# A change to a kernel

A Trainium2 kernel in raw Bass. Each change is traced through the code before it is run; then its result is given, and at the end why.

## The inputs

From the reference program:

~~~python
kernel_name = 'mk_vit_tower_d1_tok_img512_r4_b5b8f3'
~~~

The reference program's inputs, by name, type and shape:

~~~text
x: float32 [64, 112, 112, 3]
L0_tok_conv_w: float32 [16, 16, 15, 128]
L0_tok_conv_b: float32 [128]
L0_tok_gamma: float32 [128]
L0_tok_beta: float32 [128]
L0_tok_dense_w: float32 [128, 128]
L0_tok_dense_b: float32 [128]
L0_attn_gamma: float32 [128]
L0_attn_w_qkv: float32 [128, 1536]
L0_attn_w_out: float32 [512, 128]
L0_ffn_Wg: float32 [128, 8]
L0_ffn_W1: float32 [8, 128, 512]
L0_ffn_b1: float32 [8, 512]
L0_ffn_W2: float32 [8, 512, 128]
L0_ffn_b2: float32 [8, 128]
~~~

## The kernel

This version passes the check below. Parts that the changes do not touch are left out, as marked.

~~~python
from contextlib import ExitStack
import numpy as np
import concourse.bass as bass
from concourse import mybir
F32 = mybir.dt.float32
F32R = mybir.dt.float32r
F16 = mybir.dt.float16
ALU = mybir.AluOpType
ACT = mybir.ActivationFunctionType
AX_X = mybir.AxisListType.X
D = 128
N = 49
IMAGES = 64
GROUPS = 8
GI = IMAGES // GROUPS
T = GI * N
TOKENS = IMAGES * N
PATCH, SIDE, CH = 16, 7, 3
K_CONV = 960
KC = 8
# ... lines 21 to 23 left out
PAIRS = 4
HD = 64
QT = T // 4
# ... lines 27 to 29 left out
TAB = 64
# ... lines 31 to 36 left out
def vit_tower(nc, patches, shifted_w, vectors, dense_w, w_qkv, w_out, w_gate, w1, w2, consts, out):
    with ExitStack() as ctx:
        def sem(name):
            return ctx.enter_context(nc.semaphore(name))
        def sb(name, shape, dt=F32, scope=ctx):
            return scope.enter_context(nc.sbuf_tensor(name, shape, dt))
        psum = ctx.enter_context(nc.psum_tensor("psum", [128, 8, 512], F32))
# ... lines 44 to 59 left out
        wv_hi = sb("wv_hi", [128, 4 * D], F32R, two)
        wv_lo = sb("wv_lo", [128, 4 * D], F32R, two)
# ... lines 62 to 65 left out
        with ExitStack() as own:
# ... lines 67 to 186 left out
            def _(dve):
# ... lines 188 to 192 left out
                for c in range(PARTS):
# ... lines 194 to 207 left out
                    nc.vector.tensor_tensor(here, here, mean.unsqueeze(2).broadcast_to([KP, PC, D]), ALU.subtract).then_inc(conv_ready, 1)
                dve.wait_ge(small_in, 48)
                nc.vector.tensor_scalar(dense_g[:, :], dense_raw[:, :], vec[:, V_GAMMA:V_GAMMA + 1], None, ALU.mult).then_inc(wprep, 1)
                dve.wait_ge(wprep, 1)
                nc.vector.tensor_reduce(dense_mean[:, :], dense_g[:, :], AX_X, ALU.add).then_inc(wprep, 1)
                dve.wait_ge(wprep, 2)
                nc.vector.tensor_scalar(dense_mean[:, :], dense_mean[:, :], 1.0 / D, None, ALU.mult).then_inc(wprep, 1)
                dve.wait_ge(wprep, 3)
                nc.vector.tensor_scalar(dense_c[:, :], dense_g[:, :], dense_mean[:, 0:1], None, ALU.subtract).then_inc(dense_ready, 1)
# ... lines 217 to 223 left out
                nc.vector.tensor_reduce(b2_sum, vec[:, V_B2:V_B2 + EXPERTS], AX_X, ALU.add).then_inc(wprep, 1)
                dve.wait_ge(wprep, 6)
                nc.vector.tensor_scalar(b2_sum, b2_sum, 2.0, None, ALU.mult).then_inc(wprep, 1)
                def scale1(g):
# ... lines 228 to 231 left out
                    nc.vector.tensor_tensor(y_normed[:, :], y[:, :], rstd1[:, :], ALU.mult).then_inc(y_normed_done, 1)
                def scale2(g):
# ... lines 234 to 238 left out
                    nc.vector.scalar_tensor_tensor(out=normed[:, bass.ds(g * T, T)], in0=CENTRED, scalar=dense_bc[:, 0:1],
                                                   in1=rstd2[:, :], op0=ALU.add, op1=ALU.mult).then_inc(normed_done, 1)
# ... lines 241 to 255 left out
            def _(pool):
                pool.wait_ge(qkv_in, 16)
                pool.wait_ge(small_in, 48)
                nc.gpsimd.tensor_scalar(qkv_raw, qkv_raw, vec[:, V_ATTNG:V_ATTNG + 1], None, ALU.mult).then_inc(qkv_steps, 1)
                pool.wait_ge(qkv_hi_done, 2)
                nc.gpsimd.tensor_tensor(wv_lo[:, :], qkv_raw[:, 8 * D:12 * D], wv_hi[:, :].bitcast(F32), ALU.subtract).then_inc(qkv_steps, 1)
                nc.gpsimd.tensor_tensor(wqk_lo[:, 0, :], qkv_raw[:, 0:8 * D], wqk_hi[:, 0, :].bitcast(F32), ALU.subtract).then_inc(qkv_steps, 1)
                with pool.Fori(0, GROUPS) as i:
                    pool.wait_ge(w1_hi_done, i + 1)
                    here = bass.ds(i * W1_PART, W1_PART)
                    nc.gpsimd.tensor_tensor(w1_lo[:, here], w1_raw[:, here], w1_hi[:, here].bitcast(F32), ALU.subtract).then_inc(qkv_steps, 1)
            @block.tensor
            def _(pe):
                def conv(g, first, last):
                    if first == 0 and not (isinstance(g, int) and g == 0):
                        pe.wait_ge(y_out, 2 * g)
                    for c in range(first, last):
# ... lines 273 to 276 left out
                        mm = pe.matmul(Y, conv_w[:, c, :], patch[:, c, :], start=(c == 0), stop=(c == KC - 1))
                        if c % PC == PC - 1:
                            mm.then_inc(conv_done, 1)
                def variance1(g):
                    pe.wait_ge(y_out, 2 * g + 1)
                    if not (isinstance(g, int) and g == 0):
                        pe.wait_ge(log1_done, g)
                    pe.matmul(VAR1, ones_mean[:, :], square[:, :], start=True, stop=True).then_inc(var1_done, 1)
                def dense(g):
                    pe.wait_ge(y_normed_done, g + 1)
                    if not (isinstance(g, int) and g == 0):
                        pe.wait_ge(normed_done, g)
                    pe.matmul(CENTRED, dense_c[:, :], y_normed[:, :], start=True, stop=True).then_inc(dense_done, 1)
                    if not (isinstance(g, int) and g == 0):
                        pe.wait_ge(residual_done, g)
                    pe.matmul(PLAIN, dense_g[:, :], y_normed[:, :], start=True, stop=True).then_inc(dense_done, 1)
                def variance2(g):
                    pe.wait_ge(square2_done, g + 1)
                    if not (isinstance(g, int) and g == 0):
# ... lines 296 to 304 left out
                with pe.Fori(1, GROUPS) as g:
# ... lines 306 to 311 left out
                variance1(GROUPS - 1)
                dense(GROUPS - 1)
                variance2(GROUPS - 1)
        with ExitStack() as own:
            x_hi = sb("x_hi", [128, T], F32R, own)
            x_lo = sb("x_lo", [128, T], F32R, own)
            xv_hi = sb("xv_hi", [128, GI, TAB], F32R, own)
            xv_lo = sb("xv_lo", [128, GI, TAB], F32R, own)
            term = sb("term", [128, 4, T], F32, own)
            q_sum = sb("q_sum", [128, 2, T], F32, own)
            k_sum = sb("k_sum", [128, 2, T], F32, own)
            q_hi = sb("q_hi", [128, PAIRS, T], F16, own)
# ... lines 324 to 340 stand in the diff
            ratio = sb("ratio", [QT, 4], F32, own)
# ... lines 342 to 360 stand in the diff
            prob_lo_done = sem("prob_lo_done")
            den_done = sem("den_done")
            pv_done = sem("pv_done")
            log_den_done = sem("log_den_done")
            inv_done = sem("inv_done")
            heads_done = sem("heads_done")
            attn_done = sem("attn_done")
            h1_done = sem("h1_done")
            centre_done = sem("centre_done")
            square3_done = sem("square3_done")
            var3_done = sem("var3_done")
            log3_done = sem("log3_done")
# ... lines 373 to 442 stand in the diff
                        qs = slice(b * N, b * N + N)
                        pe.matmul(to, k_hi[:, j, b, :], q_hi[:, j, qs], start=False, stop=False)
# ... lines 445 to 471 stand in the diff
                    mm.then_inc(attn_done, 1)
                def centre_h(g):
                    pe.wait_ge(h1_done, g + 1)
                    pe.matmul(psum[:, X1, 0:T], centre, residual[:, bass.ds(g * T, T)], start=True, stop=True).then_inc(centre_done, 1)
                def variance3(g):
                    pe.wait_ge(square3_done, g + 1)
                    pe.matmul(psum[:, X0, 0:T], ones_mean[:, :], square3[:, :], start=True, stop=True).then_inc(var3_done, 1)
                def router(g):
                    pe.wait_ge(ffn_x_done, g + 1)
                    for t in range(4):
                        mm = pe.matmul(psum[0:QT, X0, 8 * t:8 * t + 8], ffn_x[:, t * QT:t * QT + QT], wg_sb[:, :], start=True, stop=True)
                    mm.then_inc(router_done, 1)
                def spread(g):
# ... lines 485 to 539 stand in the diff
                    for h in range(2):
# ... lines 541 to 580 stand in the diff
                def router_ratio(g):
                    act.wait_ge(small_done, 4 * g + 1)
                    nc.scalar.activation(ratio[:, :], gap[:, :], ACT.Exp).then_inc(ratio_done, 1)
                def keep_scales(g):
# ... lines 585 to 630 stand in the diff
                    nc.vector.tensor_tensor(x_lo[:, 0:T], here, x_hi[:, 0:T].bitcast(F32), ALU.subtract).then_inc(x_lo_done, 1)
# ... lines 632 to 674 stand in the diff
                    nc.vector.tensor_tensor(here, psum[:, X0, 0:T], here, ALU.add).then_inc(h1_done, 1)
                def norm_ffn(g):
                    dve.wait_ge(rstd3_done, g + 1)
                    nc.vector.tensor_tensor(ffn_x[:, :], psum[:, X1, 0:T], rstd3[:, :], ALU.mult).then_inc(ffn_x_done, 1)
                def router_top(g):
# ... lines 680 to 687 stand in the diff
                    dve.wait_ge(ratio_done, g + 1)
                    nc.vector.tensor_scalar(den2[:, :], ratio[:, :], 1.0, None, ALU.add).then_inc(small_done, 1)
                    dve.wait_ge(small_done, 4 * g + 2)
                    nc.vector.reciprocal(weight[:, 0, :], den2[:, :]).then_inc(small_done, 1)
                    dve.wait_ge(small_done, 4 * g + 3)
                    nc.vector.tensor_tensor(weight[:, 1, :], weight[:, 0, :], ratio[:, :], ALU.mult).then_inc(small_done, 1)
                    dve.wait_ge(small_done, 4 * g + 4)
# ... lines 695 to 754 stand in the diff
                    pool.wait_ge(rope_done, 2 * n + 2)
                    pool.wait_ge(qk_hi_done, 3 * n + 1)
                    nc.gpsimd.tensor_tensor(q_lo[:, j, :], q_sum[:, j % 2, :], q_hi[:, j, :], ALU.subtract).then_inc(qk_lo_done, 1)
                    for h in range(2):
                        rows = slice(TAB * h, TAB * h + TAB)
                        pool.wait_ge(qk_hi_done, 3 * n + 2 + h)
                        if h:
                            pool.wait_ge(qk_lo_done, 3 * n + 2)
                        nc.gpsimd.tensor_tensor(k_lo[rows, j, :, TAB * h:TAB * h + N],
                                                k_sum[rows, j % 2, :].rearrange("p (b n) -> p b n", b=GI),
                                                k_hi[rows, j, :, TAB * h:TAB * h + N], ALU.subtract).then_inc(qk_lo_done, 1)
# ... lines 766 to 795 stand in the diff
            LEAD = 4
            f_hi = sb("f_hi", [128, TOKENS], F32R, own)
            f_lo = sb("f_lo", [128, TOKENS], F32R, own)
# ... lines 799 to 817 left out
            def _(pe):
                def up(g, c):
# ... lines 820 to 822 left out
                    if not (isinstance(g, int) and n < DEPTH):
                        pe.wait_ge(scaled_done, n - DEPTH + 1)
                    xs = bass.ds(g * T, T)
                    to = psum[:, c % DEPTH, 0:T]
                    ws = slice(c * D, c * D + D)
                    pe.matmul(to, w1_hi[:, ws], f_hi[:, xs], start=True, stop=False)
                    pe.matmul(to, w1_hi[:, ws], f_lo[:, xs], start=False, stop=False)
                    pe.matmul(to, w1_lo[:, ws], f_hi[:, xs], start=False, stop=True).then_inc(up_done, 1)
                def down(g, c):
                    pe.wait_ge(hidden_done, FC * g + c + 1)
                    if isinstance(g, int) and g == 0 and c % (FC // W2_PARTS) == 0:
                        pe.wait_ge(w2_in[c // (FC // W2_PARTS)], 16)
                    if c == 0 and not (isinstance(g, int) and g == 0):
                        pe.wait_ge(result_done, g)
                    pe.matmul(psum[:, SUM, 0:T], w2_sb[:, c, :], hidden[:, c % DEPTH, :],
# ... lines 838 to 854 left out
            def _(dve):
                def split(g):
# ... lines 857 to 859 left out
                    nc.vector.tensor_tensor(f_lo[:, here], normed[:, here], f_hi[:, here].bitcast(F32), ALU.subtract).then_inc(f_split, 1)
                def scale(g, c):
# ... lines 862 to 865 left out
                    nc.vector.tensor_tensor(scaled[:, c % DEPTH, :].rearrange("p (i t) -> p i t", i=2),
                                            psum[:, c % DEPTH, 0:T].unsqueeze(1).broadcast_to([128, 2, T]),
                                            scales[:, bass.ds(g, 1), :].rearrange("p a (i t) -> p (a i) t", i=2),
                                            ALU.mult).then_inc(scaled_done, 1)
# ... lines 870 to 887 left out
                last = GROUPS - 1
# ... lines 889 to 950 left out
def _layout_patches(x):
    side = SIDE * PATCH
# ... lines 953 to 956 left out
    rows, columns = starts + order[:, 0], starts + order[:, 1]
# ... lines 958 to 1000 left out
~~~

## The check

Each version is built for the chip and then run in the instruction-level simulator with its race detector on. The run must end, and the outputs must be finite and agree with the reference within bounds. A version can fail by a data race, a semaphore race, a deadlock, NaN or inf, wrong values, a read of memory that it has not written, or a refusal by the build. The simulator fills memory that was never written with NaN and refuses most reads of bytes that still belong to an earlier tile. The race detector takes semaphore waits and drains, with what follows from them, as order. Queue order serves between TensorE's matmuls and transposes, except in the row-tile case below; on another engine it does not order a compute instruction's write after an earlier compute instruction's read, whatever the distance. It also counts as data races, when nothing orders them, two engines on one PSUM bank and 32-partition quadrant, reads included; two matmuls from different row tiles of one tiling mode into one bank and quadrant; and two Pool instructions in which different Q7 cores both read or both write the same 16 partitions, the cores being counted from each operand's start partition. A wait on an engine's compute instruction covers its earlier compute instructions. Most reads of SBUF or PSUM bytes last written under another tensor's name are refused, padding included.

## Change 1, to the kernel above

~~~diff
--- before.py
+++ after.py
@@ -324,17 +324,17 @@
             q_lo = sb("q_lo", [128, PAIRS, T], F16, own)
             k_hi = sb("k_hi", [128, PAIRS, GI, 2 * TAB], F16, own)
             k_lo = sb("k_lo", [128, PAIRS, GI, 2 * TAB], F16, own)
-            v_hi = sb("v_hi", [128, GI, PAIRS, D], F16, own)
-            v_lo = sb("v_lo", [128, GI, PAIRS, D], F16, own)
+            v_hi = [sb(f"v_hi{i}", [128, GI, PAIRS, D], F16, own) for i in range(2)]
+            v_lo = [sb(f"v_lo{i}", [128, GI, PAIRS, D], F16, own) for i in range(2)]
             row_max = sb("row_max", [128, 2, GI], F32, own)
             neg_max = sb("neg_max", [128, 2, T], F32R, own)
             prob = sb("prob", [128, 2, T], F32, own)
             prob_hi = sb("prob_hi", [128, 2, T], F16, own)
             prob_lo = sb("prob_lo", [128, 2, T], F16, own)
-            inv_den = sb("inv_den", [128, 2, T], F32, own)
+            inv_den = sb("inv_den", [128, T], F32, own)
             heads_out = sb("heads_out", [128, PAIRS, T], F32, own)
             square3 = sb("square3", [128, T], F32, own)
-            rstd3 = sb("rstd3", [128, T], F32, own)
+            rstd3 = square3
             ffn_x = sb("ffn_x", [128, T], F32, own)
             top = sb("top", [QT, 4, 8], F32, own)
             gap = sb("gap", [QT, 4], F32, own)
@@ -342,19 +342,19 @@
             den2 = sb("den2", [QT, 4], F32, own)
             weight = sb("weight", [QT, 2, 4], F32, own)
             weight_diag = sb("weight_diag", [QT, 8, QT], F32, own)
-            s_fill = sem("s_fill")
-            s_fill_dve = sem("s_fill_dve")
+            k_fill = sem("k_fill")
+            v_fill = sem("v_fill")
+            dve_fill = sem("dve_fill")
             x_hi_done = sem("x_hi_done")
             x_lo_done = sem("x_lo_done")
             xv_done = sem("xv_done")
             proj_done = sem("proj_done")
-            proj_left = sem("proj_left")
+            bank_left = [sem(f"bank_left{i}") for i in range(3)]
             rope_done = sem("rope_done")
             qk_hi_done = sem("qk_hi_done")
             qk_lo_done = sem("qk_lo_done")
             v_hi_done = sem("v_hi_done")
             scores_done = sem("scores_done")
-            max_done = sem("max_done")
             neg_done = sem("neg_done")
             logits_done = sem("logits_done")
             prob_done = sem("prob_done")
@@ -373,70 +373,82 @@
             rstd3_done = sem("rstd3_done")
             ffn_x_done = sem("ffn_x_done")
             router_done = sem("router_done")
+            ffn_in_done = sem("ffn_in_done")
             top_done = sem("top_done")
             small_done = sem("small_done")
             ratio_done = sem("ratio_done")
             diag_done = sem("diag_done")
             spread_done = sem("spread_done")
             scales_done = sem("scales_done")
-            ffn_in_done = sem("ffn_in_done")
-            P0, P1, SC, LG, OUT, DEN, X0, X1 = range(8)
+            RING, LG, OUT, DEN, X0, X1 = 0, 3, 4, 5, 6, 7
             cos = const[:, C_COS:C_COS + T]
             sin = const[:, C_SIN:C_SIN + T]
             neg_id = const[:, C_NEGID:C_NEGID + N].unsqueeze(1).broadcast_to([128, GI, N])
-            ITEMS = 20
-            FIRST = (0, 8, 12, 16)
-            V_FIRST = 4
+            RING_ORDER = []
+            for j in range(PAIRS):
+                RING_ORDER += [("scores", (j - 1) % PAIRS)] + [("qk", 4 * j + n) for n in range(4)]
+                if j < 2:
+                    RING_ORDER += [("v", 2 * j), ("v", 2 * j + 1)]
+            USES = len(RING_ORDER) // 3
+            PROJ = [x for x in RING_ORDER if x[0] != "scores"]
+            def ring(kind, n):
+                return RING_ORDER.index((kind, n)) % 3
+            def bank(kind, n):
+                return psum[:, RING + ring(kind, n), :]
+            def bank_turn(g, kind, n):
+                return USES * g + RING_ORDER.index((kind, n)) // 3
+            def score_turn(g, j):
+                return bank_turn(g + 1 if j == PAIRS - 1 else g, "scores", j)
+            def proj_count(g, kind, n):
+                return len(PROJ) * g + PROJ.index((kind, n)) + 1
+            def before(g, j, back):
+                return (g, j - back) if j >= back else (g - 1, j - back + PAIRS)
+            def known(g):
+                return isinstance(g, int)
             block = own.enter_context(nc.Block())
-            def zero(g):
-                return isinstance(g, int) and g == 0
             @block.tensor
             def _(pe):
-                def bank(i):
-                    return psum[:, P0 + i % 2, :]
-                def claim(g, i):
-                    if not (zero(g) and i < 2):
-                        pe.wait_ge(proj_left, ITEMS * g + i - 1)
+                def claim(g, kind, n):
+                    if not (known(g) and bank_turn(g, kind, n) <= 0):
+                        pe.wait_ge(bank_left[ring(kind, n)], bank_turn(g, kind, n))
                 def project(g, j):
                     if j == 0:
                         pe.wait_ge(x_lo_done, g + 1)
                     for n, (side, swapped) in enumerate(((0, 0), (0, 1), (1, 0), (1, 1))):
-                        i = FIRST[j] + n
-                        claim(g, i)
+                        claim(g, "qk", 4 * j + n)
                         at = (side * PAIRS + j) * D
                         hi, lo = wqk_hi[:, swapped, at:at + D], wqk_lo[:, swapped, at:at + D]
-                        to = bank(i)[:, 0:T]
+                        to = bank("qk", 4 * j + n)[:, 0:T]
                         pe.matmul(to, hi, x_hi[:, 0:T], start=True, stop=False)
                         pe.matmul(to, hi, x_lo[:, 0:T], start=False, stop=False)
                         pe.matmul(to, lo, x_hi[:, 0:T], start=False, stop=True).then_inc(proj_done, 1)
-                def values(g):
+                def values(g, p):
                     pe.wait_ge(xv_done, 2 * g + 2)
-                    for p in range(GI // 2):
-                        i = V_FIRST + p
-                        claim(g, i)
-                        hi = xv_hi[:, 2 * p:2 * p + 2, :].rearrange("p b n -> p (b n)")
-                        lo = xv_lo[:, 2 * p:2 * p + 2, :].rearrange("p b n -> p (b n)")
-                        to = bank(i)
-                        pe.matmul(to, hi, wv_hi[:, :], start=True, stop=False)
-                        pe.matmul(to, lo, wv_hi[:, :], start=False, stop=False)
-                        pe.matmul(to, hi, wv_lo[:, :], start=False, stop=True).then_inc(proj_done, 1)
+                    claim(g, "v", p)
+                    hi = xv_hi[:, 2 * p:2 * p + 2, :].rearrange("p b n -> p (b n)")
+                    lo = xv_lo[:, 2 * p:2 * p + 2, :].rearrange("p b n -> p (b n)")
+                    to = bank("v", p)
+                    pe.matmul(to, hi, wv_hi[:, :], start=True, stop=False)
+                    pe.matmul(to, lo, wv_hi[:, :], start=False, stop=False)
+                    pe.matmul(to, hi, wv_lo[:, :], start=False, stop=True).then_inc(proj_done, 1)
                 def scores(g, j):
                     pe.wait_ge(qk_hi_done, 3 * (PAIRS * g + j) + 3)
-                    if not (zero(g) and j == 0):
-                        pe.wait_ge(max_done, PAIRS * g + j)
+                    claim(g + 1 if j == PAIRS - 1 else g, "scores", j)
                     pe.ldweights(headrows[:, :], tile_position=(0, 0))
-                    for h in range(2):
-                        rows = slice(TAB * h, TAB * h + TAB)
-                        for b in range(GI):
-                            mm = pe.matmul(psum[TAB * h:TAB * h + N, SC, b * N:b * N + N],
+                    to = bank("scores", j)
+                    for b in range(GI):
+                        for h in range(2):
+                            rows = slice(TAB * h, TAB * h + TAB)
+                            mm = pe.matmul(to[TAB * h:TAB * h + N, b * N:b * N + N],
                                            q_hi[rows, j, b * N:b * N + N],
                                            k_hi[rows, j, b, TAB * h:TAB * h + N], start=True, stop=True)
                     mm.then_inc(scores_done, 1)
                 def logits(g, j):
-                    pe.wait_ge(neg_done, PAIRS * g + j + 1)
-                    pe.wait_ge(qk_lo_done, 3 * (PAIRS * g + j) + 3)
-                    if not (zero(g) and j == 0):
-                        pe.wait_ge(prob_done, 2 * (PAIRS * g + j))
+                    n = PAIRS * g + j
+                    pe.wait_ge(neg_done, n + 1)
+                    pe.wait_ge(qk_lo_done, 3 * n + 3)
+                    if not (known(g) and n == 0):
+                        pe.wait_ge(prob_done, 2 * n)
                     pe.matmul(psum[:, LG, 0:T], heads_r[:, :], neg_max[:, j % 2, :], start=True, stop=False)
                     for b in range(GI):
                         to = psum[:, LG, b * N:b * N + N]
@@ -445,27 +457,28 @@
                         pe.matmul(to, k_hi[:, j, b, :], q_lo[:, j, qs], start=False, stop=False)
                         mm = pe.matmul(to, k_lo[:, j, b, :], q_hi[:, j, qs], start=False, stop=(b == GI - 1))
                     mm.then_inc(logits_done, 1)
-                def weigh(g, j):
+                def weigh(g, j, odd):
                     n = PAIRS * g + j
                     pe.wait_ge(prob_lo_done, n + 1)
-                    if not (zero(g) and j == 0):
+                    if not (known(g) and n == 0):
                         pe.wait_ge(log_den_done, n)
                     pe.matmul(psum[:, DEN, 0:T], headrows[:, :], prob_hi[:, j % 2, :], start=True, stop=False)
                     pe.matmul(psum[:, DEN, 0:T], headrows[:, :], prob_lo[:, j % 2, :], start=False, stop=True).then_inc(den_done, 1)
                     if j == 0:
-                        pe.wait_ge(proj_left, ITEMS * g + V_FIRST + GI // 2)
-                    if not (zero(g) and j == 0):
+                        for p in range(GI // 2):
+                            pe.wait_ge(bank_left[ring("v", p)], bank_turn(g, "v", p) + 1)
+                    if not (known(g) and n == 0):
                         pe.wait_ge(heads_done, n)
                     for b in range(GI):
                         to = psum[:, OUT, b * N:b * N + N]
                         ps = slice(b * N, b * N + N)
-                        pe.matmul(to, v_hi[:, b, j, :], prob_hi[:, j % 2, ps], start=True, stop=False)
-                        pe.matmul(to, v_hi[:, b, j, :], prob_lo[:, j % 2, ps], start=False, stop=False)
-                        mm = pe.matmul(to, v_lo[:, b, j, :], prob_hi[:, j % 2, ps], start=False, stop=True)
+                        pe.matmul(to, v_hi[odd][:, b, j, :], prob_hi[:, j % 2, ps], start=True, stop=False)
+                        pe.matmul(to, v_hi[odd][:, b, j, :], prob_lo[:, j % 2, ps], start=False, stop=False)
+                        mm = pe.matmul(to, v_lo[odd][:, b, j, :], prob_hi[:, j % 2, ps], start=False, stop=True)
                     mm.then_inc(pv_done, 1)
                 def project_out(g):
                     pe.wait_ge(heads_done, PAIRS * (g + 1))
-                    if not zero(g):
+                    if not (known(g) and g == 0):
                         pe.wait_ge(scales_done, 2 * g)
                     for j in range(PAIRS):
                         mm = pe.matmul(psum[:, X0, 0:T], wo_sb[:, j, :], heads_out[:, j, :], start=(j == 0), stop=(j == PAIRS - 1))
@@ -485,55 +498,53 @@
                     pe.wait_ge(diag_done, g + 1)
                     pe.matmul(psum[:, X1, 0:T], ones[0:QT, :], weight_diag[:, 0:4, :], start=True, stop=True).then_inc(spread_done, 1)
                     pe.matmul(psum[:, X0, 0:T], ones[0:QT, :], weight_diag[:, 4:8, :], start=True, stop=True).then_inc(spread_done, 1)
-                def group(g, prev):
-                    project(g, 0)
-                    if prev is not None:
-                        weigh(prev, 2)
-                        weigh(prev, 3)
-                    values(g)
-                    project(g, 1)
-                    if prev is not None:
-                        project_out(prev)
-                    project(g, 2)
-                    if prev is not None:
-                        centre_h(prev)
-                    scores(g, 0)
-                    project(g, 3)
-                    if prev is not None:
-                        variance3(prev)
-                    scores(g, 1)
-                    logits(g, 0)
-                    if prev is not None:
-                        router(prev)
-                    scores(g, 2)
-                    logits(g, 1)
-                    weigh(g, 0)
-                    if prev is not None:
-                        spread(prev)
-                    scores(g, 3)
-                    logits(g, 2)
-                    weigh(g, 1)
-                    logits(g, 3)
-                pe.wait_ge(s_fill, 4)
-                pe.wait_ge(s_fill_dve, 3)
+                def slot(g, j, odd, now=True, last=True, older=True):
+                    at1, at2 = before(g, j, 1), before(g, j, 2)
+                    one, two_back = (now if j >= 1 else last), (now if j >= 2 else last)
+                    if one:
+                        scores(*at1)
+                    if j == 3 and last:
+                        centre_h(g - 1)
+                    if now:
+                        project(g, j)
+                        if j < 2:
+                            values(g, 2 * j)
+                            values(g, 2 * j + 1)
+                    if j == 2 and last:
+                        project_out(g - 1)
+                    if two_back:
+                        weigh(*at2, odd if j >= 2 else 1 - odd)
+                    if j == 3 and last:
+                        variance3(g - 1)
+                    if j == 0 and older:
+                        router(g - 2)
+                    if j == 1 and older:
+                        spread(g - 2)
+                    if one:
+                        logits(*at1)
+                pe.wait_ge(k_fill, 2)
+                pe.wait_ge(v_fill, 4)
+                pe.wait_ge(dve_fill, 2)
+                pe.wait_ge(bank_left[ring("scores", PAIRS - 1)], 1)
                 pe.wait_ge(attn_in, 32)
-                group(0, None)
-                with pe.Fori(1, GROUPS) as g:
-                    group(g, g - 1)
-                last = GROUPS - 1
-                weigh(last, 2)
-                weigh(last, 3)
-                project_out(last)
-                centre_h(last)
-                variance3(last)
-                router(last)
-                spread(last)
+                for j in range(PAIRS):
+                    slot(0, j, 0, last=False, older=False)
+                for j in range(PAIRS):
+                    slot(1, j, 1, older=False)
+                with pe.Fori(2, GROUPS, 2) as g:
+                    for odd in range(2):
+                        for j in range(PAIRS):
+                            slot(g + odd, j, odd)
+                for j in range(PAIRS):
+                    slot(GROUPS, j, 0, now=False)
+                for j in range(2):
+                    slot(GROUPS + 1, j, 1, now=False, last=False)
             @block.scalar
             def _(act):
                 def high(g, j):
                     n = PAIRS * g + j
                     act.wait_ge(rope_done, 2 * n + 1)
-                    if not zero(g):
+                    if not (known(g) and g == 0):
                         act.wait_ge(logits_done, n - PAIRS + 1)
                     nc.scalar.activation(q_hi[:, j, :], q_sum[:, j % 2, :], ACT.Copy).then_inc(qk_hi_done, 1)
                     act.wait_ge(rope_done, 2 * n + 2)
@@ -541,40 +552,39 @@
                         rows = slice(TAB * h, TAB * h + TAB)
                         nc.scalar.activation(k_hi[rows, j, :, TAB * h:TAB * h + N],
                                              k_sum[rows, j % 2, :].rearrange("p (b n) -> p b n", b=GI), ACT.Copy).then_inc(qk_hi_done, 1)
-                def high_values(g):
-                    if not zero(g):
-                        act.wait_ge(pv_done, PAIRS * g)
-                    for p in range(GI // 2):
-                        i = V_FIRST + p
-                        act.wait_ge(proj_done, ITEMS * g + i + 1)
-                        for b in range(2):
-                            for h in range(2):
-                                src = psum[TAB * b:TAB * b + N, P0 + i % 2, :].rearrange("p (j h d) -> p j h d", j=PAIRS, h=2)
-                                nc.scalar.activation(v_hi[TAB * h:TAB * h + N, 2 * p + b, :, HD * h:HD * h + HD],
-                                                     src[:, :, h, :], ACT.Copy).then_inc(v_hi_done, 1)
+                def high_values(g, p, odd):
+                    act.wait_ge(proj_done, proj_count(g, "v", p))
+                    if not (known(g) and g < 2):
+                        act.wait_ge(pv_done, PAIRS * (g - 1))
+                    for b in range(2):
+                        for h in range(2):
+                            src = bank("v", p)[TAB * b:TAB * b + N, :].rearrange("p (j h d) -> p j h d", j=PAIRS, h=2)
+                            nc.scalar.activation(v_hi[odd][TAB * h:TAB * h + N, 2 * p + b, :, HD * h:HD * h + HD],
+                                                 src[:, :, h, :], ACT.Copy).then_inc(v_hi_done, 1)
                 def exponent(g, j):
                     n = PAIRS * g + j
                     act.wait_ge(logits_done, n + 1)
-                    if not (zero(g) and j < 2):
-                        act.wait_ge(den_done, n - 1)
+                    if not (known(g) and n < 2):
+                        act.wait_ge(prob_lo_done, n - 1)
+                    nc.scalar.activation(prob[:, j % 2, :], psum[:, LG, 0:T], ACT.Exp, scale=HD ** -0.5).then_inc(prob_done, 1)
+                    if not (known(g) and n < 2):
                         act.wait_ge(pv_done, n - 1)
-                    nc.scalar.activation(prob[:, j % 2, :], psum[:, LG, 0:T], ACT.Exp, scale=HD ** -0.5).then_inc(prob_done, 1)
                     nc.scalar.activation(prob_hi[:, j % 2, :], psum[:, LG, 0:T], ACT.Exp, scale=HD ** -0.5).then_inc(prob_done, 1)
                 def inverse(g, j):
                     n = PAIRS * g + j
                     act.wait_ge(den_done, n + 1)
-                    if not (zero(g) and j < 2):
-                        act.wait_ge(heads_done, n - 1)
-                    nc.scalar.activation(inv_den[:, j % 2, :], psum[:, DEN, 0:T], ACT.Ln).then_inc(log_den_done, 1)
+                    if not (known(g) and n == 0):
+                        act.wait_ge(heads_done, n)
+                    nc.scalar.activation(inv_den[:, :], psum[:, DEN, 0:T], ACT.Ln).then_inc(log_den_done, 1)
                     act.wait_ge(log_den_done, n + 1)
-                    nc.scalar.activation(inv_den[:, j % 2, :], inv_den[:, j % 2, :], ACT.Exp, scale=-1.0).then_inc(inv_done, 1)
+                    nc.scalar.activation(inv_den[:, :], inv_den[:, :], ACT.Exp, scale=-1.0).then_inc(inv_done, 1)
                 def square_h(g):
                     act.wait_ge(centre_done, g + 1)
+                    if not (known(g) and g == 0):
+                        act.wait_ge(ffn_x_done, g)
                     nc.scalar.activation(square3[:, :], psum[:, X1, 0:T], ACT.Square).then_inc(square3_done, 1)
                 def norm3(g):
                     act.wait_ge(var3_done, g + 1)
-                    if not zero(g):
-                        act.wait_ge(ffn_x_done, g)
                     nc.scalar.activation(rstd3[:, :], psum[:, X0, 0:T], ACT.Ln, bias=eps_ln).then_inc(log3_done, 1)
                     act.wait_ge(log3_done, g + 1)
                     nc.scalar.activation(rstd3[:, :], rstd3[:, :], ACT.Exp, scale=-0.5).then_inc(rstd3_done, 1)
@@ -585,46 +595,46 @@
                     for i, x in enumerate((X1, X0)):
                         act.wait_ge(spread_done, 2 * g + i + 1)
                         nc.scalar.activation(scales[:, bass.ds(g, 1), i * T:i * T + T], psum[:, x, 0:T].unsqueeze(1), ACT.Copy).then_inc(scales_done, 1)
-                def group(g, prev):
-                    high(g, 0)
-                    if prev is not None:
-                        inverse(prev, 2)
-                        inverse(prev, 3)
-                    high_values(g)
-                    high(g, 1)
-                    high(g, 2)
-                    if prev is not None:
-                        square_h(prev)
-                    high(g, 3)
-                    if prev is not None:
-                        norm3(prev)
-                    exponent(g, 0)
-                    if prev is not None:
-                        router_ratio(prev)
-                    exponent(g, 1)
-                    inverse(g, 0)
-                    if prev is not None:
-                        keep_scales(prev)
-                    exponent(g, 2)
-                    inverse(g, 1)
-                    exponent(g, 3)
+                def slot(g, j, odd, now=True, last=True, older=True):
+                    at2 = before(g, j, 2)
+                    two_back = now if j >= 2 else last
+                    if two_back:
+                        exponent(*at2)
+                    if j == 3 and last:
+                        square_h(g - 1)
+                    if j == 0 and older:
+                        norm3(g - 2)
+                    if j == 2 and older:
+                        keep_scales(g - 2)
+                    if now:
+                        high(g, j)
+                        if j < 2:
+                            high_values(g, 2 * j, odd)
+                            high_values(g, 2 * j + 1, odd)
+                    if two_back:
+                        inverse(*at2)
+                    if j == 0 and older:
+                        router_ratio(g - 2)
                 act.preload_act_table_set("natural_log_exp_and_others")
-                act.wait_ge(s_fill, 4)
-                group(0, None)
-                with act.Fori(1, GROUPS) as g:
-                    group(g, g - 1)
-                last = GROUPS - 1
-                inverse(last, 2)
-                inverse(last, 3)
-                square_h(last)
-                norm3(last)
-                router_ratio(last)
-                keep_scales(last)
+                act.wait_ge(k_fill, 2)
+                act.wait_ge(v_fill, 4)
+                for j in range(PAIRS):
+                    slot(0, j, 0, last=False, older=False)
+                for j in range(PAIRS):
+                    slot(1, j, 1, older=False)
+                with act.Fori(2, GROUPS, 2) as g:
+                    for odd in range(2):
+                        for j in range(PAIRS):
+                            slot(g + odd, j, odd)
+                for j in range(PAIRS):
+                    slot(GROUPS, j, 0, now=False)
+                for j in range(3):
+                    slot(GROUPS + 1, j, 1, now=False, last=False)
             @block.vector
             def _(dve):
                 def split(g):
-                    if not zero(g):
-                        dve.wait_ge(proj_done, ITEMS * g)
+                    if not (known(g) and g == 0):
+                        dve.wait_ge(proj_done, len(PROJ) * g)
                     here = normed[:, bass.ds(g * T, T)]
                     nc.vector.tensor_copy(x_hi[:, 0:T], here).then_inc(x_hi_done, 1)
                     dve.wait_ge(x_hi_done, g + 1)
@@ -632,43 +642,42 @@
                     dve.wait_ge(x_lo_done, g + 1)
                     for to, part in ((xv_hi, x_hi), (xv_lo, x_lo)):
                         nc.vector.tensor_copy(to[:, :, 0:N], part[:, :].bitcast(F32).rearrange("p (b n) -> p b n", b=GI)).then_inc(xv_done, 1)
-                def rope(g, j):
-                    for n, table in enumerate((cos, sin, cos, sin)):
-                        i = FIRST[j] + n
-                        dve.wait_ge(proj_done, ITEMS * g + i + 1)
-                        if not (zero(g) and j == 0):
-                            dve.wait_ge(rope_done, 2 * (PAIRS * g + j) - 1 + n // 2)
-                        nc.vector.tensor_tensor(term[:, n, :], psum[:, P0 + i % 2, 0:T], table, ALU.mult).then_inc(proj_left, 1)
-                def low_values(g):
-                    for p in range(GI // 2):
-                        i = V_FIRST + p
-                        dve.wait_ge(v_hi_done, 16 * g + 4 * p + 4)
-                        for b in range(2):
-                            for h in range(2):
-                                src = psum[TAB * b:TAB * b + N, P0 + i % 2, :].rearrange("p (j h d) -> p j h d", j=PAIRS, h=2)
-                                where = (slice(TAB * h, TAB * h + N), 2 * p + b, slice(None), slice(HD * h, HD * h + HD))
-                                last = nc.vector.tensor_tensor(v_lo[where], src[:, :, h, :], v_hi[where], ALU.subtract)
-                        last.then_inc(proj_left, 1)
+                def rope(g, j, side):
+                    for n, table in ((2 * side, cos), (2 * side + 1, sin)):
+                        dve.wait_ge(proj_done, proj_count(g, "qk", 4 * j + n))
+                        if not (known(g) and g == 0 and j == 0):
+                            dve.wait_ge(rope_done, 2 * (PAIRS * g + j) - 1 + side)
+                        nc.vector.tensor_tensor(term[:, n, :], bank("qk", 4 * j + n)[:, 0:T], table,
+                                                ALU.mult).then_inc(bank_left[ring("qk", 4 * j + n)], 1)
+                def low_values(g, p, odd):
+                    dve.wait_ge(v_hi_done, 16 * g + 4 * p + 4)
+                    for b in range(2):
+                        for h in range(2):
+                            src = bank("v", p)[TAB * b:TAB * b + N, :].rearrange("p (j h d) -> p j h d", j=PAIRS, h=2)
+                            where = (slice(TAB * h, TAB * h + N), 2 * p + b, slice(None), slice(HD * h, HD * h + HD))
+                            done = nc.vector.tensor_tensor(v_lo[odd][where], src[:, :, h, :], v_hi[odd][where], ALU.subtract)
+                            if b and h:
+                                done.then_inc(bank_left[ring("v", p)], 1)
                 def row_maximum(g, j):
                     n = PAIRS * g + j
                     dve.wait_ge(scores_done, n + 1)
-                    if not (zero(g) and j < 2):
+                    if not (known(g) and n < 2):
                         dve.wait_ge(neg_done, n - 1)
-                    nc.vector.tensor_reduce(row_max[:, j % 2, :], psum[:, SC, 0:T].rearrange("p (b n) -> p b n", b=GI),
-                                            AX_X, ALU.max).then_inc(max_done, 1)
+                    nc.vector.tensor_reduce(row_max[:, j % 2, :], bank("scores", j)[:, 0:T].rearrange("p (b n) -> p b n", b=GI),
+                                            AX_X, ALU.max).then_inc(bank_left[ring("scores", j)], 1)
                 def low_prob(g, j):
                     n = PAIRS * g + j
                     dve.wait_ge(prob_done, 2 * n + 2)
-                    if not (zero(g) and j < 2):
+                    if not (known(g) and n < 2):
                         dve.wait_ge(pv_done, n - 1)
                     nc.vector.tensor_tensor(prob_lo[:, j % 2, :], prob[:, j % 2, :], prob_hi[:, j % 2, :], ALU.subtract).then_inc(prob_lo_done, 1)
                 def normalise(g, j):
                     n = PAIRS * g + j
                     dve.wait_ge(inv_done, n + 1)
                     dve.wait_ge(pv_done, n + 1)
-                    if j == 0 and not zero(g):
+                    if j == 0 and not (known(g) and g == 0):
                         dve.wait_ge(attn_done, g)
-                    nc.vector.tensor_tensor(heads_out[:, j, :], psum[:, OUT, 0:T], inv_den[:, j % 2, :], ALU.mult).then_inc(heads_done, 1)
+                    nc.vector.tensor_tensor(heads_out[:, j, :], psum[:, OUT, 0:T], inv_den[:, :], ALU.mult).then_inc(heads_done, 1)
                 def add_residual(g):
                     dve.wait_ge(attn_done, g + 1)
                     here = residual[:, bass.ds(g * T, T)]
@@ -680,8 +689,8 @@
                     dve.wait_ge(router_done, g + 1)
                     nc.vector.tensor_copy(normed[:, bass.ds(g * T, T)], ffn_x[:, :]).then_inc(ffn_in_done, 1)
                     for t in range(4):
-                        last = nc.vector.max(out=top[:, t, :], in_=psum[0:QT, X0, 8 * t:8 * t + 8])
-                    last.then_inc(top_done, 1)
+                        done = nc.vector.max(out=top[:, t, :], in_=psum[0:QT, X0, 8 * t:8 * t + 8])
+                    done.then_inc(top_done, 1)
                     dve.wait_ge(top_done, g + 1)
                     nc.vector.tensor_tensor(gap[:, :], top[:, :, 1], top[:, :, 0], ALU.subtract).then_inc(small_done, 1)
                 def router_weights(g):
@@ -695,60 +704,62 @@
                     nc.vector.tensor_tensor(weight_diag[:, :, :],
                                             weight[:, :, :].rearrange("p i t -> p (i t)").unsqueeze(2).broadcast_to([QT, 8, QT]),
                                             ident[0:QT, 0:QT].unsqueeze(1).broadcast_to([QT, 8, QT]), ALU.mult).then_inc(diag_done, 1)
-                def group(g, prev, nxt):
-                    rope(g, 0)
-                    if prev is not None:
-                        normalise(prev, 2)
-                        normalise(prev, 3)
-                    low_values(g)
-                    rope(g, 1)
-                    if prev is not None:
-                        add_residual(prev)
-                    rope(g, 2)
-                    row_maximum(g, 0)
-                    rope(g, 3)
-                    if nxt:
+                def slot(g, j, odd, now=True, last=True, older=True, split_next=True):
+                    at1, at2 = before(g, j, 1), before(g, j, 2)
+                    one, two_back = (now if j >= 1 else last), (now if j >= 2 else last)
+                    if one:
+                        row_maximum(*at1)
+                    if now:
+                        rope(g, j, 0)
+                    if two_back:
+                        low_prob(*at2)
+                    if j == 0 and older:
+                        norm_ffn(g - 2)
+                    if j == 1 and older:
+                        router_weights(g - 2)
+                    if now:
+                        rope(g, j, 1)
+                    if j == 3 and split_next:
                         split(g + 1)
-                    row_maximum(g, 1)
-                    if prev is not None:
-                        norm_ffn(prev)
-                    low_prob(g, 0)
-                    if prev is not None:
-                        router_top(prev)
-                    row_maximum(g, 2)
-                    low_prob(g, 1)
-                    normalise(g, 0)
-                    if prev is not None:
-                        router_weights(prev)
-                    row_maximum(g, 3)
-                    low_prob(g, 2)
-                    normalise(g, 1)
-                    low_prob(g, 3)
-                nc.vector.memset(psum[:, SC, 0:T], 0.0).then_inc(s_fill_dve, 1)
-                nc.vector.memset(xv_hi[:, :, :].bitcast(F32), 0.0).then_inc(s_fill_dve, 1)
-                nc.vector.memset(xv_lo[:, :, :].bitcast(F32), 0.0).then_inc(s_fill_dve, 1)
-                dve.wait_ge(s_fill_dve, 3)
+                    if now and j < 2:
+                        low_values(g, 2 * j, odd)
+                        low_values(g, 2 * j + 1, odd)
+                    if j == 2 and last:
+                        add_residual(g - 1)
+                    if j == 0 and older:
+                        router_top(g - 2)
+                    if two_back:
+                        normalise(*at2)
+                nc.vector.memset(psum[:, RING:RING + 3, :], 0.0).then_inc(bank_left[ring("scores", PAIRS - 1)], 1)
+                nc.vector.memset(xv_hi[:, :, :].bitcast(F32), 0.0).then_inc(dve_fill, 1)
+                nc.vector.memset(xv_lo[:, :, :].bitcast(F32), 0.0).then_inc(dve_fill, 1)
+                dve.wait_ge(dve_fill, 2)
+                dve.wait_ge(bank_left[ring("scores", PAIRS - 1)], 1)
                 split(0)
-                dve.wait_ge(s_fill, 4)
-                group(0, None, True)
-                with dve.Fori(1, GROUPS - 1) as g:
-                    group(g, g - 1, True)
-                last = GROUPS - 1
-                group(last, last - 1, False)
-                normalise(last, 2)
-                normalise(last, 3)
-                add_residual(last)
-                norm_ffn(last)
-                router_top(last)
-                router_weights(last)
+                for j in range(PAIRS):
+                    slot(0, j, 0, last=False, older=False)
+                for j in range(PAIRS):
+                    slot(1, j, 1, older=False)
+                with dve.Fori(2, GROUPS - 2, 2) as g:
+                    for odd in range(2):
+                        for j in range(PAIRS):
+                            slot(g + odd, j, odd)
+                for odd in range(2):
+                    for j in range(PAIRS):
+                        slot(GROUPS - 2 + odd, j, odd, split_next=not odd)
+                for j in range(PAIRS):
+                    slot(GROUPS, j, 0, now=False, split_next=False)
+                for j in range(2):
+                    slot(GROUPS + 1, j, 1, now=False, last=False, split_next=False)
             @block.gpsimd
             def _(pool):
                 def rope_sum(g, j):
                     n = PAIRS * g + j
-                    if not (zero(g) and j < 2):
+                    if not (known(g) and n < 2):
                         pool.wait_ge(qk_lo_done, 3 * (n - 2) + 3)
                     for k, to in enumerate((q_sum, k_sum)):
-                        pool.wait_ge(proj_left, ITEMS * g + FIRST[j] + 2 * k + 2)
+                        for i in (2 * k, 2 * k + 1):
+                            pool.wait_ge(bank_left[ring("qk", 4 * j + i)], bank_turn(g, "qk", 4 * j + i) + 1)
                         nc.gpsimd.tensor_tensor(to[:, j % 2, :], term[:, 2 * k, :], term[:, 2 * k + 1, :], ALU.add).then_inc(rope_done, 1)
                 def low(g, j):
                     n = PAIRS * g + j
@@ -766,30 +777,32 @@
                     pool.wait_ge(qk_lo_done, 3 * n + 3)
                 def negate(g, j):
                     n = PAIRS * g + j
-                    pool.wait_ge(max_done, n + 1)
-                    if not (zero(g) and j < 2):
+                    pool.wait_ge(bank_left[ring("scores", j)], score_turn(g, j) + 1)
+                    if not (known(g) and n < 2):
                         pool.wait_ge(logits_done, n - 1)
                     nc.gpsimd.tensor_tensor(neg_max[:, j % 2, :].rearrange("p (b n) -> p b n", b=GI),
                                             row_max[:, j % 2, :].unsqueeze(2).broadcast_to([128, GI, N]), neg_id, ALU.mult).then_inc(neg_done, 1)
-                def group(g):
-                    rope_sum(g, 0)
-                    low(g, 0)
-                    rope_sum(g, 1)
-                    low(g, 1)
-                    rope_sum(g, 2)
-                    negate(g, 0)
-                    low(g, 2)
-                    rope_sum(g, 3)
-                    negate(g, 1)
-                    low(g, 3)
-                    negate(g, 2)
-                    negate(g, 3)
-                for t in (k_hi, k_lo, v_hi, v_lo):
-                    nc.gpsimd.memset(t[:, :, :, :].bitcast(F32), 0.0).then_inc(s_fill, 1)
-                pool.wait_ge(s_fill, 4)
-                group(0)
-                with pool.Fori(1, GROUPS) as g:
-                    group(g)
+                def slot(g, j, now=True, last=True):
+                    if now if j >= 1 else last:
+                        negate(*before(g, j, 1))
+                    if now:
+                        rope_sum(g, j)
+                        low(g, j)
+                for t in (k_hi, k_lo):
+                    nc.gpsimd.memset(t[:, :, :, :].bitcast(F32), 0.0).then_inc(k_fill, 1)
+                for t in (*v_hi, *v_lo):
+                    nc.gpsimd.memset(t[:, :, :, :].bitcast(F32), 0.0).then_inc(v_fill, 1)
+                pool.wait_ge(k_fill, 2)
+                pool.wait_ge(v_fill, 4)
+                for j in range(PAIRS):
+                    slot(0, j, last=False)
+                for j in range(PAIRS):
+                    slot(1, j)
+                with pool.Fori(2, GROUPS, 2) as g:
+                    for odd in range(2):
+                        for j in range(PAIRS):
+                            slot(g + odd, j)
+                slot(GROUPS, 0, now=False)
         two.close()
         with ExitStack() as own:
             DEPTH = 4
~~~

### Trace

1. Hunks in order.
   - Buffers: v_hi and v_lo become two tensors each, inv_den loses an axis, and rstd3 becomes square3.
   - Semaphores: fills become k_fill, v_fill and dve_fill. proj_left and max_done become bank_left[0..2].
   - PSUM: banks 0..2 form a ring, then LG=3, OUT=4, DEN=5, X0=6, X1=7.
   - PE: claims go by ring turn, scores interleave h, and weigh takes a parity.
   - ACT: high_values takes a parity, exponent, inverse and square_h get new waits, and norm3 loses one.
   - DVE: rope is split by side, and the starting memset covers three banks.
   - Pool: negate waits on bank_left.
   - All four engines: slot() replaces group(), with loops from 2 in steps of 2 and drained tails.

2. Ring table. RING_ORDER is scores3(0), qk0-3(1-4), v0,v1(5,6), scores0(7), qk4-7(8-11), v2,v3(12,13), scores1(14), qk8-11(15-18), scores2(19), qk12-15(20-23). That is 24 entries, so USES=8. Bank 0 has indices 0,3,...,21, bank 1 has 1,4,...,22, bank 2 has 2,5,...,23.

3. Is the first lap counted right? Group 0 has no scores3 before it, but the DVE memset increments bank_left[0] to 1 in its place. qk0 (bank 1, turn 0) and qk1 (bank 2, turn 0) skip the claim; PE has already waited bank_left[0]>=1, which follows the memset of all three banks. qk2 (bank 0, turn 1) needs 1. Pool then needs qk2's turn+1=2, reached by rope. scores(0,3) claims bank_turn(1)=8, and bank 0 holds 1+7=8 after qk13. Row_maximum makes it 9, which is negate's 8+1. For g=5, scores3 claims 48, the memset plus 47 releases.

4. Do releases come in ring order? DVE slot runs row_maximum, rope side 0, rope side 1, then low_values 2j and 2j+1, exactly the table order. All increments of bank_left are DVE's, so no other engine can meet a wait early. low_values increments only on b=h=1, and this covers its earlier three instructions.

5. proj_count. PROJ has 20 entries, in the order qk0-3,v0,v1,qk4-7,v2,v3,qk8-15. PE issues project(j), then values(2j), values(2j+1), which agrees. split(g+1) waits 20(g+1), covering every reader of x_hi, x_lo and xv. It stands in slot (g,3) after both rope sides, so qk14 and qk15 can claim the banks released by scores2 and qk12. No cycle forms there.

6. Scores share a bank between row tiles. h=0 reads rows 0:64 and writes partitions 0:49; h=1 reads 64:128 and writes 64:113. The quadrants are disjoint, so interleaving h inside b meets neither the row-tile collision nor a shared has_written region. scores_done on the last one covers the others.

7. row_maximum reads all 128 partitions, yet scores write only 49 and 49. The old SC had zeros at 49:64. scores0 in bank 1 now finds qk3's data there, and scores1 finds qk7's. Those bytes are finite, under the name psum, and ordered by the claim. They are multiplied by neg_id rows that lie outside the 49 tokens. The contents of neg_id and heads_r are left out; an N-column negative identity per head implies zeros in those rows. This is a remaining uncertainty, not a shown fault.

8. v parity. slot(g,0) and (g,1) weigh group g-1 with 1-odd; slots 2 and 3 weigh g with odd. Tail slot(8,0,0) uses v[1] for group 7, correct. high_values(g) waits pv_done>=4(g-1), so weigh(g-2,3) has finished reading that parity. For g<2 there is no earlier user. low_values reads v_hi after v_hi_done, and its v_lo write inherits the pv_done wait. DVE no longer waits for the fills, but ACT waited v_fill>=4 before any v_hi_done, which closes v_lo against Pool's memset.

9. prob buffers, n=5. exponent waits prob_lo_done>=4, so low_prob(3) has read prob[1] and prob_hi[1]. Then pv_done>=4 closes PE's reads of prob_hi[1] before the second Exp. logits(6) waits prob_done>=12, so LG is free. inv_den: inverse(n) waits heads_done>=n, exactly normalise(n-1)'s read.

10. rstd3 on square3. norm3 waits var3_done, hence PE's read of square3 is over. norm_ffn reads after rstd3_done. The next square_h waits ffn_x_done>=g, so the removed wait in norm3 is implied by square_h and var3.

11. X banks. spread(g-2) is in PE slot (g,1), keep_scales in ACT slot (g,2), and project_out(g-1) waits scales_done>=2(g-1). centre_h(g-1) follows and overwrites X1 safely. variance3 writes X0 after h1 and centre_h. router(g-1) waits ffn_x_done, after norm3 read X0. spread waits diag_done, after router_top's reads.

12. Deadlock, a middle slot s. PE: scores(s-1), project(s), values, weigh(s-2), logits(s-1). ACT: exponent(s-2) needs logits(s-2), PE's previous slot; high(s) needs Pool and rope. DVE: low_prob(s-2) needs that exponent. PE's v1 claim needs rope side 1, behind low_prob and norm_ffn(g-2), whose variance3 ran in PE slot (g-1,3). router_top needs router, issued after weigh(s-2), and weigh needs only heads_done of s-3. router_weights needs router_ratio of slot (g,0). Every edge points backward.

13. Trips. The PE, ACT and Pool loops take g=2,4,6; DVE takes 2,4 and prints 6 and 7, where split_next stops after split(7). Tails: slot(8) gives scores(7,3), exponent(7,2), exponent(7,3), project_out(7), centre_h(7), variance3(7), and slot(9) gives router(7), spread(7), keep_scales(7). Pool slot(8,0) gives negate(7,3). Nothing is missed or doubled.

14. Pool cores. low ends with a wait on 3n+3 before the next negate. negate and rope_sum start at partition 0, so cores agree. term writes wait 2n-1+side, matching the Pool sums of n-1. q_hi writes wait logits_done>=n-3, as before.

15. Space. v adds 2*8192=16384 bytes; inv_den and rstd3 give back 3136, net +13248 per partition. Too many outer tensors are left out for a total. The Trainium skill's SBUF page leaves about 208 KiB usable on trn2. The printed part looks large but does not show an overflow.

16. Weighing. No race, miscount or cycle was found. The riskiest new access is the full-height row_maximum over a recycled ring bank, closed for order by the claim and for definedness by the full-height qk data that step 7 finds there. Its values rest on zero rows in neg_id. SBUF room is the second doubt. The forecast is that the version should pass.

Verdict before the run: it passes the check (chance of passing: 80 in 100).

### Result

The version passed the check.

## Why change 1 passed

A near version deadlocked:

~~~text
DeadlockException: Deadlock detected!
simulate(): machine quiescent with 46 timeline(s) still parked — deadlock:
  core 0 I-2260: parked on SemWait { wait: SyncWait { sync_type: semaphore, id: 154, ant_name: Some("logits_done"), wait_mode: sem_ge_imm, wait_value: Some(2), wait_reg: None }, receive_overhead_ns: 8 }
  core 0 I-2837: parked on SemWait { wait: SyncWait { sync_type: semaphore, id: 158, ant_name: Some("pv_done"), wait_mode: sem_ge_imm, wait_value: Some(1), wait_reg: None }, receive_overhead_ns: 7 }
[cut]
~~~

From that version to this one:

~~~diff
--- before.py
+++ after.py
@@ -355,5 +355,4 @@
             qk_lo_done = sem("qk_lo_done")
             v_hi_done = sem("v_hi_done")
-            v_lo_done = sem("v_lo_done")
             scores_done = sem("scores_done")
             neg_done = sem("neg_done")
@@ -467,5 +466,6 @@
                     pe.matmul(psum[:, DEN, 0:T], headrows[:, :], prob_lo[:, j % 2, :], start=False, stop=True).then_inc(den_done, 1)
                     if j == 0:
-                        pe.wait_ge(v_lo_done, GI // 2 * (g + 1))
+                        for p in range(GI // 2):
+                            pe.wait_ge(bank_left[ring("v", p)], bank_turn(g, "v", p) + 1)
                     if not (known(g) and n == 0):
                         pe.wait_ge(heads_done, n)
~~~

PE must not multiply by `v_hi[odd]` and `v_lo[odd]` before DVE has made the low halves. The rule comes from the code: a wait needs an increment that names the same semaphore. `low_values` signals only through `done.then_inc(bank_left[ring("v", p)], 1)`, and the passing `weigh` waits on exactly that, at `bank_turn(g, "v", p) + 1`. For group 0 these are bank 2 at 2, bank 0 at 3, bank 0 at 5 and bank 1 at 5. All are reached in slots 0 and 1, before slot 2 calls `weigh(0, 0)`. Bank 0's count includes the opening memset.

The near version waited `pe.wait_ge(v_lo_done, GI // 2 * (g + 1))`, which is 4 for group 0. The fix removes only the declaration and that wait, so no increment of `v_lo_done` stood anywhere. `weigh(0, 0)` had already issued the DEN matmuls, then stopped. Behind it in PE's order stood its own OUT matmuls, so `pv_done` stayed 0, and `logits(0, 1)`, so `logits_done` stayed 1. The message shows a wait on each: one for `logits_done` at 2, likely ACT's `exponent(0, 1)`, and one for `pv_done` at 1, likely DVE's `normalise(0, 0)`. PE's own wait is not in the printed part of the message.

On a chip. No chip run of this version is shown, and a pass in the simulator leaves that open.

The trace in hindsight. The forecast was right. Steps 3, 4 and 12 carry it: ring counts, release order and slot order hold when recounted. Step 12 is false at "weigh needs only heads_done of s-3": it also waits for `prob_lo_done` at n + 1, set by `low_prob` of s-2 in the same slot, for `log_den_done`, and at j = 0 for four `bank_left` counts. Its conclusion, no cycle, still holds: `low_prob` of s-2 needs `exponent` of s-2, which needs `logits` from the slot before, and the DVE work ahead of it in the slot (`row_maximum`, `rope` side 0) needs only PE work that stands before `weigh` and Pool work of earlier slots. No step tested the four `bank_left` waits in `weigh`, where the near version hung. Step 7 rested on left-out contents of `neg_id` and `heads_r`, step 15 on left-out tensors; the pass settles both for the check.

To carry over. When a change merges or renames semaphores, pair every wait with an increment of that same semaphore and recount the target, including waits that sit in the middle of a helper such as `weigh`, after its first matmuls.
